# A change to a kernel

A Trainium2 kernel in raw Bass. Each change is traced through the code before it is run; then its result is given, and at the end why.

## The inputs

From the reference program:

~~~python
kernel_name = 'mk_gnn_resnorm_d2_gnn_r32_1cd0ec'
~~~

The reference program's inputs, by name, type and shape:

~~~text
x: float32 [3125, 128]
src: int32 [100000]
dst: int32 [100000]
edge_weight: float32 [100000]
L0_gnn_Ws: float32 [2, 128, 128]
L0_gnn_bs: float32 [2, 128]
L0_gnn_Wn: float32 [2, 128, 128]
L0_gnn_bn: float32 [2, 128]
L0_gnn_Wa: float32 [2, 256]
L0_gnn_ba: float32 [2]
L0_gnn_gamma: float32 [2, 128]
L0_gnn_beta: float32 [2, 128]
L1_gnn_kernel: float32 [128, 128]
L1_gnn_bias: float32 [128]
~~~

## The kernel

This version passes the check below. Parts that the changes do not touch are left out, as marked.

~~~python
from contextlib import ExitStack
import concourse.bass as bass
from concourse import mybir
ALU = mybir.AluOpType
ACT = mybir.ActivationFunctionType
AX = mybir.AxisListType
F32 = mybir.dt.float32
F16 = mybir.dt.float16
BF16 = mybir.dt.bfloat16
I32 = mybir.dt.int32
I16 = mybir.dt.int16
U8 = mybir.dt.uint8
EPS_NORM = 1e-5
EPS_SCORE = 1e-6
SCALE = float(1 << 15)
BOUND = (60000.0 + 4095.0 / 256) / SCALE
ROUND = float(3 << 22)
def gnn_kernel(nc, x, src, dst, edge_weight, Ws, bs, Wn, bn, Wa, ba, gamma, beta, kernel1, bias1, out):
    N, D = x.shape
    E = src.shape[0]
    L = Ws.shape[0]
    P = 125
    T = N // P
# ... lines 24 to 26 left out
    PER_BANK = 4
    BANKFULS = -(-T // PER_BANK)
    NW = D + 2
    ONE, B = D, D + 1
    WIN = 2
    GW = 25
    KEYS = WIN * T
    COLS = -(-N // (WIN * P))
    GROUPS = -(-N // (WIN * GW))
    SLOTS = 128
    HV = 128
# ... lines 38 to 41 left out
    SPLIT = [(0, 9), (9, 17), (17, 25)]
    CW = COLS * P * WIN
    GC = GW * WIN
    JT = 5
    JC = JT * P
    NJ = T // JT
    READY = [-(-(j + 1) * JC // GC) for j in range(NJ)]
    RING = 4
    def span(q):
        return range(q * PER_BANK, min(T, (q + 1) * PER_BANK))
    CHUNKS = L * NJ
    STEPS = [(c, r) for c in range(NJ) for r in range(T)]
    EARLY = 5 * PER_BANK
    STEPS += [(c, r) for rs in (range(EARLY), range(EARLY, T)) for c in (NJ, NJ + 1) for r in rs]
    STEPS += [(c, r) for c in range(NJ + 2, CHUNKS) for r in range(T)]
# ... lines 57 to 63 stand in the diff
        n = READY[j + 1] - READY[j]
        for k in range(n):
            COUNT_AT[READY[j] + k] = j * T + int((k + 0.5) * 22 / n)
    def pieces_of(q, l):
# ... lines 68 to 70 left out
    PIECES, NODE_AT, PIECE_BANK = [], [], []
# ... lines 72 to 79 left out
    for q, at in ((0, 46), (1, 71), (2, 96)):
        for k, kind in enumerate(pieces_of(q, 1)):
            place(at + 2 * k + (k > 0), (kind, q, 1), 7)
    for q, at in ((3, 119), (5, 146)):
        for k, kind in enumerate(pieces_of(q, 1)):
            for r in (q, q + 1):
                if kind in pieces_of(r, 1):
                    place(at + 2 * k + (k > 0) + r - q, (kind, r, 1), (7, 6, 5, 4)[(2 * k + r - q) % 4])
# ... lines 88 to 96 stand in the diff
    def by_scalar(piece):
        return piece[0] in ("turn", "logit", "last", "parts")
    PIECE_NO = {p: i for i, p in enumerate(PIECES)}
    def copied_count(piece):
        scalar = by_scalar(piece)
        return sum(by_scalar(p) == scalar for p in PIECES[:PIECE_NO[piece] + 1])
    V_PARTS = [(3, "den"), (4, "sums"), (9, "residual"), (10, "stats"), (11, "spread"), (17, "gamma"), (18, "beta")]
    V_OUTER = [(19, "again"), (20, "stats2"), (21, "spread2"), (24, "norm2")]
    S_PARTS = [(7, "gelu"), (15, "norm")]
    def parts_after(n, table, outer=()):
# ... lines 107 to 112 left out
    with ExitStack() as ctx:
        def sb(name, shape, dt=F32):
            return ctx.enter_context(nc.sbuf_tensor(name, shape, dt))
        def sem(name):
            return ctx.enter_context(nc.semaphore(name))
        ps = ctx.enter_context(nc.psum_tensor("ps", [128, 8, 512], F32))
        xs = sb("xs", [P, T, D])
        xa = sb("xa", [128, T * D])
        nb = sb("nb", [128, T * NW])
# ... lines 122 to 125 left out
        wpairs = sb("weight_pairs", [128, COLS * 5 * GW, 2, 2], F16)
        hot = sb("hot", [128, 2 * GW * (HV + KEYS)], F16)
# ... lines 128 to 151 left out
        hcur = sb("hcur", [P, 2, 2, D])
# ... lines 153 to 167 left out
        accT = xa[:, 0:N]
        accum = xa[0:P, 0:T * D].rearrange("p (t d) -> p t d", d=D)
        NB = [a[0:P, 0:T * NW].rearrange("p (t d) -> p t d", d=NW) for a in (nb, nb2)]
        KW = nb[:, 0:2 * KEYS * GW].bitcast(F16).rearrange("q (s w j k) -> q s w j k", s=2, w=GW, j=2)
# ... lines 172 to 178 stand in the diff
        flat = arena[:]
        class Carve:
            def __init__(self):
                self.at = 0
            def __call__(self, parts, n):
# ... lines 184 to 196 left out
        both_e = cut(P, K)
        parts_e = cut(P, K).bitcast(F16).rearrange("p (k j) -> p k j", j=2)
        above = cut(P, (COLS * P + 1) // 2).bitcast(F16)[:, 0:COLS * P]
        rise = cut(P, (T + 2) // 2).bitcast(F16)[:, 0:T + 1]
# ... lines 201 to 207 stand in the diff
        cut = Carve()
        src_i = cut(P, K).bitcast(I32)
        dst_i = cut(P, K).bitcast(I32)
# ... lines 211 to 286 left out
        A_hot = sem("C_onehots_ready")
        A_bank = sem("C_banks_ready")
        A_ev = sem("C_banks_copied")
        B_s = sem("scores_ready")
        B_p = sem("counted_scores_ready")
        B_mm = sem("attention_steps_done")
        B_ev = sem("sums_copied")
        pre_gelu = sem("pre_gelu_ready")
        gelu_ok = sem("gelu_ready")
        spread_ok = sem("deviations_ready")
        spread2_ok = sem("outer_deviations_ready")
        aggr_ok = sem("means_and_variances_ready")
        root_ok = sem("inverse_roots_ready")
        norm_ok = sem("rows_normalised")
        new_x = sem("features_ready")
        v_chain = sem("vector_chain_of_chunks")
# ... lines 303 to 309 stand in the diff
        C_ev = sem("W_banks_copied")
        C_t = sem("W_transposes_ready")
        C_tev = sem("W_transposes_copied")
        C_h = sem("h_rows_copied")
        C_o = sem("out_products_ready")
        C_add = sem("out_products_added")
# ... lines 316 to 337 left out
        tiles = "(t p) d -> p t d"
        ROWS = ((0, 112), (112, P))
# ... lines 340 to 343 left out
        PART_HALVES = ((0, 8), (8, COLS))
# ... lines 345 to 365 left out
        LAST_G = GROUPS - 5 * LAST
        FREE_A, FREE_AEV = 4, 3
        FREE_B = RING
        FREE_C, FREE_CEV, FREE_T, FREE_TEV, FREE_O, FREE_ADD = 4, 3, 14, 2, 7, 7
        BUILD_BANK = (4, 5, 6)
# ... lines 371 to 378 stand in the diff
                column(i * 2 + 4, 0, 5, 3)
            for s in range(3 + 2 * ((LAST - 3) // 2), LAST):
                column(s, s % 2, 5, 3)
            column(LAST, LAST % 2, LAST_G, 3)
        def behind_items(ks):
# ... lines 384 to 398 left out
        def products_in(ng, g):
            at, found = -1, []
            for kind, a, b in column_items(ng):
                if kind == "build":
                    at = a
# ... lines 404 to 411 left out
        def general_loads(sp, l):
            if l == 0:
                sp.wait_ge(A_ev, 3 * READY[0] + FREE_AEV)
                sp.dma_start(src_i, src.rearrange("(p k) -> p k", k=K)).then_inc(g_in, 16)
# ... lines 416 to 422 stand in the diff
                sp.dma_start(a_table.rearrange("(o n) d -> o (n d)", o=1), ab[0:1, 0:N]).then_inc(tab, 16)
            else:
                wait_units(sp, units_by(L))
                sp.dma_start(h_table.rearrange(tiles, p=P), so[:]).then_inc(tab, 16)
            sp.wait_ge(tab, 32 * (l + 1) if l < L else 32 * L + 16)
        @block.sync
        def _(sp):
            by_k = "(p k) -> p k"
            for r0, r1 in ROWS:
                sp.dma_start(dst_e[r0:r1], dst.rearrange(by_k, k=K)[r0:r1]).then_inc(dst_in, 16)
            for r0, r1 in ((0, 112), (112, P - 1)):
                sp.dma_start(prev_e[1 + r0:1 + r1], dst[0:E - K].rearrange(by_k, k=K)[r0:r1]).then_inc(dst_in, 16)
            for r0, r1 in ROWS:
                sp.dma_start(src_e[r0:r1], src.rearrange(by_k, k=K)[r0:r1]).then_inc(src_in, 16)
            sp.wait_ge(src_in, 32)
            for r0, r1 in ROWS:
                sp.dma_start(xs[r0:r1], x.rearrange(tiles, p=P)[r0:r1]).then_inc(xs_in, 16)
            for r0, r1 in ROWS:
                sp.dma_start(wgt_e[r0:r1], edge_weight.rearrange(by_k, k=K)[r0:r1]).then_inc(wgt_in, 16)
# ... lines 442 to 446 left out
                sp.dma_start(gam[:, l, :], gamma[l].partition_broadcast(P)).then_inc(w_in[1], 16)
                sp.dma_start(bet[:, l, :], beta[l].partition_broadcast(P)).then_inc(w_in[1], 16)
            sp.dma_start(kern[:], kernel1).then_inc(w_in[1], 16)
# ... lines 450 to 462 stand in the diff
            for q in range(BANKFULS):
                t = span(q)
                sp.wait_ge(fin_ok, q + 1)
                for r0, r1 in ROWS:
                    sp.dma_start(out.rearrange(tiles, p=P)[r0:r1, t.start:t.stop, :], so[r0:r1, t.start:t.stop, :]).then_inc(out_ok, 16)
            sp.wait_ge(out_ok, 32 * BANKFULS)
# ... lines 469 to 476 left out
        def _(pool):
# ... lines 478 to 482 left out
            nc.gpsimd.iota(iota16[:], pattern=[[1, HV]], base=0, channel_multiplier=0, allow_small_or_imprecise_dtypes=True).then_inc(reps, 1)
            nc.gpsimd.memset(minus_mid[:], -(KEYS - 1) / 2).then_inc(half_ok, 1)
            nc.gpsimd.memset(minus_half[:], -0.5).then_inc(half_ok, 1)
            nc.gpsimd.memset(limit[:], KEYS * KEYS / 4).then_inc(half_ok, 1)
            pool.wait_ge(z_out, 32)
            pool.wait_ge(bidx_ok, 1)
            for c in range(COLS):
                pool.indirect_dma_start(near_z[:, c, :] if c < NEAR else far_z[:, c - NEAR, :], None, z_words,
                                        bass.IndirectOffsetOnAxis(bidx[:, c:c + 1], 0)).then_inc(near_in if c < NEAR else far_in, 16)
            pool.wait_ge(w_out, 32)
            for c in range(COLS):
                pool.indirect_dma_start(parts_w[:, c, :], None, w_words,
                                        bass.IndirectOffsetOnAxis(bidx[:, c:c + 1], 0)).then_inc(parts_in, 16)
            pool.wait_ge(half_ok, 3)
            fast = is_fast(pool)
            with pool.If(fast == 1):
                k = 0
                for n in range(NSTEPS + 1):
                    parts = parts_after(n, V_PARTS, V_OUTER) if n < NSTEPS else [("spread", CHUNKS - 1), ("spread2", CHUNKS - 1)]
# ... lines 502 to 505 left out
                for q in range(BANKFULS):
                    spread(pool, k + q, q % 2, len(span(q))).then_inc(y_ok, 1)
            with pool.If(fast == 0):
                uses = 0
                for l in range(PASSES):
                    pool.wait_ge(tab, 32 * (l + 1) if l < L else 32 * L + 16)
                    with pool.Fori(0, K) as k:
                        pool.wait_ge(g_idx[l], k * 2 + 2)
                        pool.wait_ge(g_msg[l], k + 1)
                        pool.sem_inc(g_go[l], 1)
                        if l < L:
                            pool.indirect_dma_start(rows, None, node_table, bass.IndirectOffsetOnAxis(gidx, 0)).then_inc(g_rows[l], 16)
                            pool.indirect_dma_start(a_dst, None, a_table, bass.IndirectOffsetOnAxis(aidx, 0)).then_inc(g_rows[l], 16)
                        else:
                            pool.indirect_dma_start(rows[:, 0:D], None, h_table, bass.IndirectOffsetOnAxis(gidx, 0)).then_inc(g_rows[l], 16)
# ... lines 521 to 523 left out
                for q in range(BANKFULS):
                    spread(pool, uses + q, q % 2, len(span(q))).then_inc(y_ok, 1)
        def wait_copied(eng, piece):
            eng.wait_ge(pc_sa if by_scalar(piece) else pc_sv, copied_count(piece))
        def count_group(pe, G):
            slot = G % 2
            pe.wait_ge(A_hot, G + 1)
            for i, (w0, w1) in enumerate(SPLIT):
                pe.wait_ge(A_ev, G * 3 + (i + 1))
                for w in range(w0, w1):
                    last = pe.matmul(ps[:, 4 + i, (w - w0) * KEYS:(w - w0 + 1) * KEYS], HI[:, slot, w, :],
                                     KEY[:, slot, w, :], start=True, stop=True)
                last.then_inc(A_bank, 1)
        def attention_step(pe, n):
            c, r = STEPS[n]
            nbl = NB[c // NJ]
            if n == FIRST_STEP[c]:
# ... lines 541 to 552 stand in the diff
            for k in range(JT):
                last = pe.matmul(ps[0:P, SUM_BANK[c] + k // 3, (k % 3) * (D + 1):(k % 3 + 1) * (D + 1)],
                                 SC[n % RING][:, k * P:(k + 1) * P], nbl[:, r, 0:D + 1],
                                 start=(r == 0 and k % 3 == 0), stop=False, skip_group_check=True)
            last.then_inc(B_mm, 1)
        def unit(pe, i):
# ... lines 559 to 579 left out
            else:
                c0, c1 = l
# ... lines 582 to 588 left out
        def bank_free(pe, i):
            b = PIECE_BANK[i]
            before = [k for k in range(i) if PIECE_BANK[k] == b]
            if before:
                wait_copied(pe, PIECES[before[-1]])
            elif b in BUILD_BANK:
                pe.wait_ge(A_ev, 3 * GROUPS + FREE_AEV)
        def piece(pe, i):
# ... lines 597 to 599 left out
            if kind == "turn":
                pe.wait_ge(new_x, (l - 1) * NJ + t[-1] // JT + 1)
                for k in t:
                    last = pe.transpose(ps[:, b, (k - t[0]) * P:(k - t[0] + 1) * P], xs[:, k, :], ident[0:P, 0:P])
            elif l:
                wait_copied(pe, ("turn", q, l))
# ... lines 606 to 612 left out
            if kind == "parts":
                if q == 0:
                    pe.wait_ge(parts_in, 16 * COLS)
                c0, c1 = PART_HALVES[q % 2]
# ... lines 617 to 627 left out
            if kind == "self":
                for m, k in enumerate(t[2:]):
                    last = pe.matmul(ps[0:P, b, m * D:(m + 1) * D], xT[:, k * P:(k + 1) * P], wideS[:, l, :], start=True, stop=True)
            if kind == "last":
# ... lines 632 to 644 stand in the diff
                for i, at in enumerate(NODE_AT):
# ... lines 646 to 663 stand in the diff
                for r in span(q):
                    last = pe.transpose(ps[0:P, bank, (r % PER_BANK) * P:(r % PER_BANK + 1) * P],
                                        W[par][:, r, k * P:(k + 1) * P], ident[0:P, 0:P])
                last.then_inc(C_t, 1)
            def product(sp, par, q, ks, turned):
                pe.wait_ge(C_tev, turned)
                if q == 0:
                    pe.wait_ge(C_h, sp + 1)
                pe.wait_ge(C_add, sp * 7 + (FREE_ADD + (q - 2 if q >= 3 else (0, -2, -1)[q])))
                n = len(span(q)) * P
                for k in range(ks):
                    last = pe.matmul(ps[:, OUT_BANK[q % 3], 0:n], hcur[:, par, k, :],
                                     WT[k][:, q * PER_BANK:q * PER_BANK + len(span(q)), :].rearrange("p r c -> p (r c)"),
                                     start=(k == 0), stop=(k == ks - 1))
                last.then_inc(C_o, 1)
# ... lines 679 to 694 stand in the diff
            pe.wait_ge(pc_sa, copied_count(("last", BANKFULS - 1, 2)))
            columns_loop(pe, column)
            def back(q):
                pe.wait_ge(C_add, LAST * 7 + q + 1 + FREE_ADD)
                if q == 0:
                    pe.wait_ge(C_ev, LAST * 15 + 3 * LAST_G + FREE_CEV)
                elif q >= 3:
# ... lines 702 to 714 left out
        def general_products(pe, l):
# ... lines 716 to 724 left out
            pe.sem_inc(g_used[l], 1)
# ... lines 726 to 729 left out
        def _(pe):
# ... lines 731 to 764 left out
            pe.sem_inc(A_bank, FREE_A)
# ... lines 766 to 789 left out
        def turned(q):
            t = span(q)
            return xT[:, t.start * P:t.stop * P]
        def bank_of_turned(q):
            return ps[:, q % 4, 0:len(span(q)) * P]
        def count_copies(act, G):
# ... lines 796 to 803 stand in the diff
            if l and r % PER_BANK == 0:
                wait_copied(act, ("mixed", r // PER_BANK, 1))
            if l and r == 0:
                wait_copied(act, ("logit", ((j + 1) * JT - 1) // PER_BANK, 1))
            act.wait_ge(B_mm, n + 1)
            nc.scalar.activation(SC[n % RING], ab[:, j * JC:(j + 1) * JC], ACT.Sigmoid, bias=NB[l][:, r, B:B + 1]).then_inc(B_s, 1)
        def scalar_part(act, kind, c):
            l, j = c // NJ, c % NJ
            if kind == "gelu":
                act.wait_ge(pre_gelu, c + 1)
                u = accum[:, j * JT:(j + 1) * JT, :]
                nc.scalar.activation(u, u, ACT.Gelu).then_inc(gelu_ok, 1)
                return
            act.wait_ge(spread_ok, c + 1)
            for k in range(JT):
                t = j * JT + k
                last = nc.scalar.activation(xs[:, t, :], xs[:, t, :], ACT.Identity, bias=nmr[:, c % 2, k:k + 1], scale=rstd[:, c % 2, k:k + 1])
            last.then_inc(norm_ok, 1)
        def copy_unit(act, i):
# ... lines 823 to 827 left out
            if kind == "last":
                t = span(q)
                nc.scalar.copy(so[:, t.start:t.stop, :], ps[0:P, b, 0:len(t) * D].rearrange("p (t d) -> p t d", d=D)).then_inc(un_sa, 1)
            elif kind == "logit":
                n = len(span(q)) * P
                nc.scalar.activation(ab[:, q * PER_BANK * P:q * PER_BANK * P + n], ps[0:P, b, 0:n], ACT.Identity, bias=ba_b[:, l:l + 1]).then_inc(un_sa, 1)
# ... lines 834 to 840 left out
        def copy_piece(act, i):
# ... lines 842 to 844 left out
            if kind == "parts":
                copy_edges(b, 0, 2 + q // 2, *PART_HALVES[q % 2]).then_inc(pc_sa, 1)
            elif kind == "turn":
                nc.scalar.copy(xT[:, t[0] * P:t[0] * P + n], ps[:, b, 0:n]).then_inc(pc_sa, 1)
            elif kind == "logit":
                nc.scalar.activation(ab[:, t[0] * P:t[0] * P + n], ps[0:P, b, 0:n], ACT.Identity, bias=ba_b[:, l:l + 1]).then_inc(pc_sa, 1)
            else:
# ... lines 852 to 859 stand in the diff
                for kind, c in parts_after(n, S_PARTS):
                    scalar_part(act, kind, c)
                for i, at in enumerate(NODE_AT):
# ... lines 863 to 919 stand in the diff
        def output_rows(act):
            for q in range(BANKFULS):
                act.wait_ge(y_ok, q + 1)
                for k, t in enumerate(span(q)):
                    last = nc.scalar.activation(so[:, t, :], so[:, t, :], ACT.Identity, bias=nmr[:, q % 2, k:k + 1], scale=rstd[:, q % 2, k:k + 1])
                last.then_inc(fin_ok, 1)
        @block.scalar
        def _(act):
            act.dma_start(wideN[:, 0, 0:D], Wn[0]).then_inc(w_in[0], 16)
            act.dma_start(wa2[:, 0, :], Wa[0, D:2 * D].partition_broadcast(D)).then_inc(w_in[0], 16)
            act.dma_start(wa1[:, 0:1], Wa[0, 0:D].unsqueeze(1)).then_inc(w_in[0], 16)
            for r0, r1 in ROWS:
                act.dma_start(biasN[r0:r1, 0, 0:D], bn[0].partition_broadcast(r1 - r0)).then_inc(w_in[0], 16)
            act.dma_start(ba_b[:, 0:1], ba[0:1].partition_broadcast(P)).then_inc(w_in[0], 16)
            act.dma_start(wideS[:, 0, :], Ws[0]).then_inc(w_in[0], 16)
            for r0, r1 in ROWS:
                act.dma_start(biasS[r0:r1, 0, :], bs[0].partition_broadcast(r1 - r0)).then_inc(w_in[0], 16)
            by_rows = "(p b) w -> p (b w)"
            act.wait_ge(z_ok, 1)
            for r0, r1 in ROWS:
                act.dma_start(z_table.rearrange(by_rows, b=T)[r0:r1], both_e[r0:r1]).then_inc(z_out, 16)
            act.dma_start(wideN[:, 1, 0:D], Wn[1]).then_inc(wide1_in, 16)
            act.dma_start(wa2[:, 1, :], Wa[1, D:2 * D].partition_broadcast(D)).then_inc(wide1_in, 16)
            act.dma_start(wa1[:, 1:2], Wa[1, 0:D].unsqueeze(1)).then_inc(wide1_in, 16)
            for r0, r1 in ROWS:
                act.dma_start(biasN[r0:r1, 1, 0:D], bn[1].partition_broadcast(r1 - r0)).then_inc(wide1_in, 16)
            def features_copied(l):
                for q in range(1, BANKFULS, 2):
                    act.wait_ge(xt_ps, l * BANKFULS + q + 1)
                    nc.scalar.copy(turned(q), bank_of_turned(q)).then_inc(xt_sa, 1)
            features_copied(0)
            act.wait_ge(bound_ok, 1)
            nc.scalar.activation(parts_e[:, :, 0], bounded, ACT.Copy, scale=SCALE).then_inc(parts_ok, 1)
            act.wait_ge(rest_ok, 1)
            nc.scalar.copy(parts_e[:, :, 1], rest).then_inc(parts_ok, 1)
            act.wait_ge(parts_ok, 2)
            for r0, r1 in ROWS:
                act.dma_start(w_table.rearrange(by_rows, b=T)[r0:r1], parts_e.rearrange("p k j -> p (k j)").bitcast(F32)[r0:r1]).then_inc(w_out, 16)
# ... lines 958 to 996 left out
            with act.If(fast == 0):
                for l in range(PASSES):
# ... lines 999 to 1002 left out
                    if l < L:
# ... lines 1004 to 1006 left out
                        for j in range(NJ):
                            act.wait_ge(g_pre, l * NJ + j + 1)
# ... lines 1009 to 1011 left out
        def onehot_of(to, a, G, n):
            at = pairs[:, a, 2 * GW * G:2 * GW * (G + 1)] if isinstance(G, int) else pairs[:, a, bass.ds(G * (2 * GW), 2 * GW)]
            return nc.vector.tensor_tensor(to.rearrange("q w (v u) -> q w v u", u=2),
                                           at.rearrange("q (w u) -> q w u", u=2).unsqueeze(2).to_broadcast([128, GW, n // 2, 2]),
                                           iota16[:, 0:n].rearrange("q (v u) -> q v u", u=2).unsqueeze(1).to_broadcast([128, GW, n // 2, 2]),
                                           ALU.is_equal)
        def count_onehots(dve, G):
            dve.wait_ge(A_bank, G * 3 + 1)
            onehot_of(HI[:, G % 2], 0, G, HV)
            onehot_of(KEY[:, G % 2], 1, G, KEYS).then_inc(A_hot, 1)
        def product(dve, n):
            c, r = STEPS[n]
            j = c % NJ
# ... lines 1025 to 1031 stand in the diff
            marks[0] += 1
        def marked(dve):
            dve.wait_ge(v_chain, marks[0])
        def sums_of(c):
            parts = []
# ... lines 1037 to 1040 left out
        def vector_part(dve, kind, c):
            l, j = c // NJ, c % NJ
            t0 = j * JT
            y, u = xs[:, t0:t0 + JT, :], accum[:, t0:t0 + JT, :]
            if kind == "den":
                dve.wait_ge(B_mm, END[c] + FREE_B)
# ... lines 1047 to 1050 left out
            elif kind == "sums":
                marked(dve)
                if l == 0:
                    dve.wait_ge(pc_sv, copied_count(("self", (t0 + JT - 1) // PER_BANK, 0)))
                else:
                    dve.wait_ge(pc_sv, copied_count(("mixed" if j == NJ - 1 else "self", min((t0 + JT - 1) // PER_BANK, BANKFULS - 1), 1)))
                for sums, scores, t, n in sums_of(c):
                    for k in range(n):
                        last = nc.vector.scalar_tensor_tensor(accum[:, t + k, :], sums[:, k, :], den[:, t + k:t + k + 1], so[:, t + k, :],
                                                              ALU.mult, ALU.add)
                last.then_inc(pre_gelu, 1)
                dve.sem_inc(B_ev, 1)
            elif kind == "residual":
                dve.wait_ge(gelu_ok, c + 1)
                dve.wait_ge(xs_in, 32)
                mark(nc.vector.tensor_tensor(y, y, u, ALU.add))
            elif kind in ("stats", "stats2"):
                marked(dve)
                for k in range(JT):
# ... lines 1070 to 1076 left out
            elif kind == "norm2":
                dve.wait_ge(spread2_ok, c - NJ + 1)
                for k in range(JT):
                    last = nc.vector.tensor_scalar(y[:, k, :], y[:, k, :], mv[:, c % 2, k, 0:1], rstd[:, c % 2, k:k + 1], ALU.subtract, ALU.mult)
                last.then_inc(new_x, 1)
# ... lines 1082 to 1084 left out
            elif kind == "beta":
                marked(dve)
                last = nc.vector.tensor_tensor(y, y, bet[:, l, :].unsqueeze(1).to_broadcast([P, JT, D]), ALU.add)
                if l == 0:
                    last.then_inc(new_x, 1)
                else:
# ... lines 1091 to 1098 stand in the diff
            mark(last)
            marked(dve)
            nc.vector.tensor_scalar(veps[:, b, 0:n], mv[:, b, 0:n, 1], EPS_NORM, None, ALU.add)
            nc.vector.tensor_scalar(nmean[:, b, 0:n], mv[:, b, 0:n, 0], -1.0, None, ALU.mult).then_inc(aggr_ok, 1)
        def copy_products(dve, i):
# ... lines 1104 to 1116 left out
            elif kind == "mixed":
                wide(0, t[-1], 1)
                last = own(NW, t[0], min(2, len(t)))
# ... lines 1120 to 1131 stand in the diff
                    if at + 2 == n and not by_scalar(PIECES[i]):
                        copy_products(dve, i)
        def output_of(dve, q, sums, mark, marked):
            t, n = span(q), len(span(q))
# ... lines 1136 to 1142 left out
            if q >= 2:
                dve.wait_ge(fin_ok, q - 1)
            aggregate(dve, q % 2, n, mark, marked)
        def last_onehots(dve):
# ... lines 1147 to 1160 stand in the diff
                dve.wait_ge(C_o, sp * 7 + (q + 1 + FREE_O))
                dve.wait_ge(C_add, sp * 7 + (q + 1))
                nc.vector.tensor_tensor(part, part, ps[:, OUT_BANK[q % 3], 0:n], ALU.add).then_inc(C_add, 1)
            def column(s, par, ng, behind):
                for g in range(ng):
                    build(s * 5 + g, (par + g) % 2)
                    if g and behind > 1:
                        for q in products_in(ng, g - 1):
                            add(s - 1, q)
                    if g == 0 and behind > 2:
                        for q in products_in(5, 4):
                            add(s - 2, q)
# ... lines 1173 to 1202 left out
        def general_sums(dve, l):
# ... lines 1204 to 1233 left out
            with dve.Fori(0, K) as k:
                nc.vector.tensor_copy(gidx, g_i[:, bass.ds(k, 1)]).then_inc(g_idx[l], 1)
                nc.vector.tensor_copy(aidx, dst_i[:, bass.ds(k, 1)]).then_inc(g_idx[l], 1)
                dve.wait_ge(g_used[l], k + 1)
                nc.vector.tensor_scalar(oh_row, iota_f[0:P, 0:P], row[:, bass.ds(k, 1)], None, ALU.is_equal).then_inc(g_hot[l], 1)
                nc.vector.tensor_scalar(oh_blk, iota_f[0:P, 0:T], blk[:, bass.ds(k, 1)], None, ALU.is_equal).then_inc(g_hot[l], 1)
                dve.wait_ge(g_hot[l], k * 2 + 2)
                nc.vector.tensor_tensor(onehot, oh_row.unsqueeze(1).to_broadcast([P, T, P]), oh_blk.unsqueeze(2).to_broadcast([P, T, P]),
                                        ALU.mult).then_inc(g_oh[l], 1)
                if l < L:
                    dve.wait_ge(g_score[l], k + 1)
                    nc.vector.tensor_scalar(oh_s, oh_blk, score, None, ALU.mult)
                    nc.vector.tensor_scalar(msg, rows[:, 0:D], score, None, ALU.mult).then_inc(g_msg[l], 1)
                else:
                    dve.wait_ge(g_rows[l], k * 16 + 16)
                    nc.vector.tensor_scalar(msg, rows[:, 0:D], wgt[:, bass.ds(k, 1)], None, ALU.mult).then_inc(g_msg[l], 1)
            dve.wait_ge(g_used[l], K + 1)
            if l == L:
                for q in range(BANKFULS):
                    n = len(span(q))
                    sums = ps[0:P, q, 0:n * D].rearrange("p (t d) -> p t d", d=D)
# ... lines 1255 to 1262 left out
            for j in range(NJ):
                y, u = xs[:, j * JT:(j + 1) * JT, :], accum[:, j * JT:(j + 1) * JT, :]
                link(nc.vector.tensor_tensor(u, u, den[:, j * JT:(j + 1) * JT].unsqueeze(2).to_broadcast([P, JT, D]), ALU.mult))
                nc.vector.tensor_tensor(u, u, so[:, j * JT:(j + 1) * JT, :], ALU.add).then_inc(g_pre, 1)
                dve.wait_ge(g_gelu, l * NJ + j + 1)
                dve.wait_ge(xs_in, 32)
                link(nc.vector.tensor_tensor(y, y, u, ALU.add))
                link(normalise(j))
# ... lines 1271 to 1277 stand in the diff
        g_steps = [0]
        g_spreads = [0]
        @block.vector
        def _(dve):
# ... lines 1282 to 1299 left out
            nc.vector.scalar_tensor_tensor(both_e, dst_e, float(N), src_e, ALU.mult, ALU.add).then_inc(z_ok, 1)
# ... lines 1301 to 1306 left out
            dve.sem_inc(consts, 1)
# ... lines 1308 to 1313 left out
            nc.vector.tensor_scalar(bidx[:], bidx_f[:], float(LASTB), float(BLOCK), ALU.min, ALU.mult).then_inc(bidx_ok, 1)
# ... lines 1315 to 1326 left out
            def copy_units(units):
                for kind, q, l in units:
# ... lines 1329 to 1332 left out
                    if kind == "wide":
                        t0, n, m, to, bias = 3 * q, min(3, T - 3 * q), NW, NB[0], biasN
                    else:
                        t0, n, m, to, bias = q * PER_BANK, len(span(q)), D, so, biasS
# ... lines 1337 to 1400 left out
~~~

## The check

Each version is built for the chip and then run in the instruction-level simulator with its race detector on. The run must end, and the outputs must be finite and agree with the reference within bounds. A version can fail by a data race, a semaphore race, a deadlock, NaN or inf, wrong values, a read of memory that it has not written, or a refusal by the build. The simulator fills memory that was never written with NaN and refuses most reads of bytes that still belong to an earlier tile.

## Change 1, to the kernel above

~~~diff
--- before.py
+++ after.py
@@ -57,7 +57,7 @@
     NSTEPS = len(STEPS)
     FIRST_STEP = [min(n for n, s in enumerate(STEPS) if s[0] == c) for c in range(CHUNKS)]
     END = [max(n for n, s in enumerate(STEPS) if s[0] == c) + 1 for c in range(CHUNKS)]
-    SUM_BANK = [0, 2, 0, 2, 0, 2, 0, 4, 0, 2]
+    SUM_BANK = [0, 2, 0, 2, 0, 2, 0, 2, 0, 2]
     STEP_OF = {s: n for n, s in enumerate(STEPS)}
     COUNT_AT = {}
     for j in range(NJ - 1):
@@ -88,9 +88,13 @@
     for q, at in ((0, 196), (1, 202), (2, 226)):
         place(at, ("turn", q, 2), 7)
         place(at + 3, ("last", q, 2), 7)
-    ENDING = [("sums", CHUNKS - 1), ("build", 0), ("turn", 3, 2), ("residual", CHUNKS - 1), ("build", 1), ("last", 3, 2),
-              ("outer", CHUNKS - 1), ("build", 2), ("again", CHUNKS - 1), ("turn", 4, 2), ("last", 4, 2), ("build", 3), ("turn", 5, 2), ("last", 5, 2),
-              ("build", 4), ("turn", 6, 2), ("last", 6, 2)]
+    KEY_STEP = (128, 150, 186, 204, 224)
+    BUILD_STEP = (177, 179, 193, 211, 231)
+    ENDING = [("sums", CHUNKS - 1), ("column", 0), ("column", 1), ("gelu", CHUNKS - 1), ("product", 0), ("build", 5), ("column", 2), ("product", 1),
+              ("residual", CHUNKS - 1), ("turn", 3, 2), ("last", 3, 2), ("column", 3), ("product", 2), ("norm", CHUNKS - 1), ("build", 6),
+              ("column", 4), ("product", 3), ("outer", CHUNKS - 1), ("turn", 4, 2), ("last", 4, 2), ("column", 5), ("product", 4), ("build", 7),
+              ("again", CHUNKS - 1), ("column", 6), ("turn", 5, 2), ("last", 5, 2), ("product", 5), ("build", 8), ("turn", 6, 2), ("last", 6, 2),
+              ("product", 6), ("build", 9)]
     for item in ENDING:
         if item[0] in ("turn", "last"):
             place(NSTEPS, item, 7)
@@ -172,7 +176,6 @@
         HI = hot[:, 0:2 * GW * HV].rearrange("q (s w v) -> q s w v", s=2, v=HV)
         KEY = hot[:, 2 * GW * HV:].rearrange("q (s w v) -> q s w v", s=2, v=KEYS)
         x_in = hot[:].bitcast(F32)[0:P, 0:T * D].rearrange("p (t d) -> p t d", d=D)
-        x_tail = nb[0:P, 2 * KEYS * GW:2 * KEYS * GW + JC // P * D].rearrange("p (t d) -> p t d", d=D)
         ident16 = score_bufs[:, 0:64].bitcast(BF16)
         identh = nb2[:, 2 * COLS * SLOTS - NEAR * SLOTS:2 * COLS * SLOTS - NEAR * SLOTS + 64].bitcast(F16)
         SC = [score_bufs[:, j * JC:(j + 1) * JC] for j in range(RING)]
@@ -201,7 +204,17 @@
         halves = cut(P, 2 * T).rearrange("p (a b) -> p a b", a=2)
         near_q = cut(P, NEAR * SLOTS).rearrange("p (c e) -> p c e", c=NEAR)
         below = cut(P, COLS * T).rearrange("p (c b) -> p c b", b=T)
-        C = flat[0:P, 0:-(-T * CW // 4)].bitcast(U8)[:, 0:T * CW].rearrange("p (r c) -> p r c", r=T)
+        C_WORDS = -(-T * JC // 4)
+        C_WIDE = [JC] * (NJ - 1) + [GROUPS * GC - (NJ - 1) * JC]
+        counts = [flat[0:P, j * C_WORDS:j * C_WORDS + -(-T * w // 4)].bitcast(U8)[:, 0:T * w].rearrange("p (r c) -> p r c", r=T)
+                  for j, w in enumerate(C_WIDE)]
+        spare = (NJ - 1) * C_WORDS + -(-T * C_WIDE[-1] // 4)
+        assert spare + JT * D <= 20352
+        slot1 = GW * HV // 2
+        x_of = [hot[:].bitcast(F32)[0:P, slot1:slot1 + JT * D], hot[:].bitcast(F32)[0:P, slot1 + JT * D:slot1 + 2 * JT * D],
+                flat[0:P, spare:spare + JT * D], hot[:].bitcast(F32)[0:P, slot1:slot1 + JT * D],
+                nb[0:P, 2 * KEYS * GW:2 * KEYS * GW + JT * D]]
+        x_of = [v.rearrange("p (t d) -> p t d", d=D) for v in x_of]
         cut = Carve()
         W = [cut(P, T * 2 * P).rearrange("p (r c) -> p r c", r=T) for _ in range(2)]
         WT = [cut(P, T * P).rearrange("p (r q) -> p r q", r=T) for _ in range(2)]
@@ -303,7 +316,7 @@
         pc_ps = sem("pieces_ready")
         pc_sv = sem("pieces_copied_by_vector")
         pc_sa = sem("pieces_copied_by_scalar")
-        x0_in = sem("input_reloaded")
+        x0_in = [sem(f"input_reloaded{j}") for j in range(NJ)]
         C_hot = sem("W_onehots_ready")
         C_key = sem("W_keys_ready")
         C_bank = sem("W_banks_ready")
@@ -371,8 +384,8 @@
         TURN_BANK = (0, 1)
         OUT_BANK = (7, 2, 3)
         BACK_BANK = (4, 5, 6)
+        FIRST_BANK = (2, 3)
         def columns_loop(eng, column):
-            column(1, 1, 5, 1)
             column(2, 0, 5, 2)
             with eng.Fori(0, (LAST - 3) // 2) as i:
                 column(i * 2 + 3, 1, 5, 3)
@@ -416,7 +429,7 @@
                 sp.dma_start(dst_i, dst.rearrange("(p k) -> p k", k=K)).then_inc(g_in, 16)
                 sp.dma_start(wgt, edge_weight.rearrange("(p k) -> p k", k=K)).then_inc(g_in, 16)
                 sp.dma_start(bias_rows, bias1.partition_broadcast(P)).then_inc(g_in, 16)
-                sp.dma_start(x_in, x.rearrange(tiles, p=P)).then_inc(x0_in, 16)
+                sp.dma_start(x_in, x.rearrange(tiles, p=P)).then_inc(x0_in[0], 16)
             if l < L:
                 wait_units(sp, units_by(l))
                 sp.dma_start(node_table.rearrange(tiles, p=P), NB[0]).then_inc(tab, 16)
@@ -450,13 +463,17 @@
             sp.dma_start(bi1[:], bias1.unsqueeze(1)).then_inc(w_in[1], 16)
             fast = is_fast(sp)
             with sp.If(fast == 1):
-                sp.wait_ge(A_bank, 3 * GROUPS + FREE_A)
-                early = T - JT
-                for r0, r1 in ROWS:
-                    sp.dma_start(x_in[r0:r1, 0:early, :], x.rearrange(tiles, p=P)[r0:r1, 0:early, :]).then_inc(x0_in, 16)
+                def reload(j):
+                    for r0, r1 in ROWS:
+                        sp.dma_start(x_of[j][r0:r1], x.rearrange(tiles, p=P)[r0:r1, j * JT:(j + 1) * JT, :]).then_inc(x0_in[j], 16)
+                reload(2)
                 sp.wait_ge(B_mm, END[NJ - 1] + FREE_B)
-                for r0, r1 in ROWS:
-                    sp.dma_start(x_tail[r0:r1], x.rearrange(tiles, p=P)[r0:r1, early:T, :]).then_inc(x0_in, 16)
+                reload(4)
+                sp.wait_ge(C_bank, 3 * 2 + FREE_C)
+                reload(0)
+                reload(1)
+                sp.wait_ge(new_x, NJ + 1)
+                reload(3)
             with sp.If(fast == 0):
                 for l in range(PASSES):
                     general_loads(sp, l)
@@ -541,12 +558,6 @@
                 before = [b for b in range(c) if SUM_BANK[b] == SUM_BANK[c]]
                 if before:
                     pe.wait_ge(B_ev, before[-1] + 1)
-                if SUM_BANK[c] == 4:
-                    for i, p in enumerate(PIECES):
-                        if PIECE_BANK[i] in (4, 5):
-                            last_of = p
-                    pe.wait_ge(pc_sv, copied_count(("mixed", BANKFULS - 1, 1)))
-                    pe.wait_ge(pc_sa, copied_count(("logit", BANKFULS - 1, 1)))
             if c >= NJ and r % PER_BANK == 0:
                 wait_copied(pe, ("mixed", r // PER_BANK, 1))
             pe.wait_ge(B_p, n + 1)
@@ -632,13 +643,33 @@
                 for m, k in enumerate(t):
                     last = pe.matmul(ps[0:P, b, m * D:(m + 1) * D], xT[:, k * P:(k + 1) * P], kern[:], start=True, stop=True)
             last.then_inc(pc_ps, 1)
+        def early_slot(G):
+            return 1 if G == 1 else 0
+        def build(pe, G, slot, i):
+            w0, w1 = SPLIT[i]
+            pe.wait_ge(C_hot, G + 1)
+            pe.wait_ge(C_ev, G * 3 + (i + 1))
+            for w in range(w0, w1):
+                for j in range(2):
+                    last = pe.matmul(ps[:, BUILD_BANK[i], (w - w0) * KEYS:(w - w0 + 1) * KEYS], HI[:, slot, w, :],
+                                     KW[:, slot, w, j, :], start=(j == 0), stop=(j == 1))
+            last.then_inc(C_bank, 1)
         def attention_products(pe):
             pe.wait_ge(w_in[L - 1], LOADS[L - 1])
             pe.wait_ge(wide_ok, L)
             wait_units(pe, len(UNITS) - 1)
             pe.sem_inc(B_mm, FREE_B)
+            pe.sem_inc(C_bank, FREE_C)
             for n in range(NSTEPS):
                 attention_step(pe, n)
+                for G, at in enumerate(BUILD_STEP):
+                    if at == n:
+                        if G == 0:
+                            pe.wait_ge(A_ev, 3 * GROUPS + FREE_AEV)
+                            pe.wait_ge(pc_sv, copied_count(("mixed", BANKFULS - 1, 1)))
+                            pe.wait_ge(pc_sa, copied_count(("logit", BANKFULS - 1, 1)))
+                        for i in range(3):
+                            build(pe, G, early_slot(G), i)
                 for G, at in COUNT_AT.items():
                     if at == n:
                         count_group(pe, G)
@@ -646,18 +677,8 @@
                     if at == n:
                         piece(pe, i)
         def last_products(pe):
-            pe.sem_inc(C_bank, FREE_C)
             pe.sem_inc(C_t, FREE_T)
             pe.sem_inc(C_o, FREE_O)
-            def build(G, slot, i):
-                w0, w1 = SPLIT[i]
-                pe.wait_ge(C_hot, G + 1)
-                pe.wait_ge(C_ev, G * 3 + (i + 1))
-                for w in range(w0, w1):
-                    for j in range(2):
-                        last = pe.matmul(ps[:, BUILD_BANK[i], (w - w0) * KEYS:(w - w0 + 1) * KEYS], HI[:, slot, w, :],
-                                         KW[:, slot, w, j, :], start=(j == 0), stop=(j == 1))
-                last.then_inc(C_bank, 1)
             def turn(par, q, k, evacs, n, bank):
                 pe.wait_ge(C_ev, evacs)
                 pe.wait_ge(C_tev, n + 1)
@@ -679,16 +700,34 @@
             def column(s, par, ng, behind):
                 for kind, a, b in column_items(ng):
                     if kind == "build":
-                        build(s * 5 + a, (par + a) % 2, b)
+                        build(pe, s * 5 + a, (par + a) % 2, b)
                     elif kind == "turn":
                         turn(1 - par, a, b, s * 15 + FREE_CEV, (s - 1) * 14 + (2 * a + b), TURN_BANK[b])
                     else:
                         product(s - 1, 1 - par, a, 2, (s - 1) * 14 + (2 * a + 2 + FREE_TEV))
-            pe.wait_ge(B_ev, CHUNKS - 2)
+            def first_column_product(q):
+                pe.wait_ge(C_tev, 2 * q + 2 + FREE_TEV)
+                if q == 0:
+                    pe.wait_ge(C_h, 1)
+                    pe.wait_ge(B_ev, CHUNKS)
+                elif q >= 2:
+                    pe.wait_ge(C_add, FREE_ADD + q - 1)
+                n = len(span(q)) * P
+                for k in range(2):
+                    last = pe.matmul(ps[:, FIRST_BANK[q % 2], 0:n], hcur[:, 0, k, :],
+                                     WT[k][:, q * PER_BANK:q * PER_BANK + len(span(q)), :].rearrange("p r c -> p (r c)"),
+                                     start=(k == 0), stop=(k == 1))
+                last.then_inc(C_o, 1)
+            pe.wait_ge(B_ev, CHUNKS - 1)
             for item in ENDING:
                 if item[0] == "build":
                     for i in range(3):
-                        build(item[1], item[1] % 2, i)
+                        build(pe, item[1], item[1] % 2, i)
+                elif item[0] == "column":
+                    for k in range(2):
+                        turn(0, item[1], k, 15 + FREE_CEV, 2 * item[1] + k, TURN_BANK[k])
+                elif item[0] == "product":
+                    first_column_product(item[1])
                 elif item[0] in ("turn", "last"):
                     piece(pe, PIECE_NO[item])
             pe.wait_ge(B_ev, CHUNKS)
@@ -796,8 +835,21 @@
             for i, (w0, w1) in enumerate(SPLIT):
                 act.wait_ge(A_bank, G * 3 + (i + 1 + FREE_A))
                 n = (w1 - w0) * WIN
-                nc.scalar.copy(C[:, :, G * GC + WIN * w0:G * GC + WIN * w0 + n],
-                               ps[0:P, 4 + i, 0:n * T].rearrange("p (c r) -> p r c", r=T)).then_inc(A_ev, 1)
+                sums = ps[0:P, 4 + i, 0:n * T].rearrange("p (c r) -> p r c", r=T)
+                c0 = G * GC + WIN * w0
+                j = min(c0 // JC, NJ - 1)
+                here = n if j == NJ - 1 else min(n, (j + 1) * JC - c0)
+                last = nc.scalar.copy(counts[j][:, :, c0 - j * JC:c0 - j * JC + here], sums[:, :, 0:here])
+                if here < n:
+                    last = nc.scalar.copy(counts[j + 1][:, :, 0:n - here], sums[:, :, here:n])
+                last.then_inc(A_ev, 1)
+        def build_copy(act, G, g, par, i):
+            w0, w1 = SPLIT[i]
+            act.wait_ge(C_bank, G * 3 + (i + 1 + FREE_C))
+            n = (w1 - w0) * WIN
+            c0 = g * GC + WIN * w0
+            nc.scalar.activation(W[par][:, :, c0:c0 + n], ps[0:P, BUILD_BANK[i], 0:n * T].rearrange("p (c r) -> p r c", r=T), ACT.Copy,
+                                 scale=1.0 / SCALE).then_inc(C_ev, 1)
         def attention_score(act, n):
             c, r = STEPS[n]
             l, j = c // NJ, c % NJ
@@ -852,8 +904,14 @@
                 nc.scalar.copy(so[:, t[0]:t[-1] + 1, :], ps[0:P, b, 0:len(t) * D].rearrange("p (t d) -> p t d", d=D)).then_inc(pc_sa, 1)
         def attention_scores(act):
             wait_units(act, len(UNITS) - 1)
+            act.sem_inc(C_ev, FREE_CEV)
             for n in range(NSTEPS):
                 attention_score(act, n)
+                for G, at in enumerate(BUILD_STEP):
+                    if at + 3 == n:
+                        act.wait_ge(B_p, max(END[NJ], END[NJ + 1]))
+                        for i in range(3):
+                            build_copy(act, G, G, 0, i)
                 for G, at in COUNT_AT.items():
                     if at + 3 == n:
                         count_copies(act, G)
@@ -863,57 +921,49 @@
                     if at + 3 == n and by_scalar(PIECES[i]):
                         copy_piece(act, i)
         def last_copies(act):
-            act.sem_inc(C_ev, FREE_CEV)
             act.sem_inc(C_tev, FREE_TEV)
-            def build(G, g, par, i):
-                w0, w1 = SPLIT[i]
-                act.wait_ge(C_bank, G * 3 + (i + 1 + FREE_C))
-                n = (w1 - w0) * WIN
-                c0 = g * GC + WIN * w0
-                nc.scalar.activation(W[par][:, :, c0:c0 + n], ps[0:P, BUILD_BANK[i], 0:n * T].rearrange("p (c r) -> p r c", r=T), ACT.Copy,
-                                     scale=1.0 / SCALE).then_inc(C_ev, 1)
             def turn(sp, q, k, n, bank):
                 act.wait_ge(C_t, n + (1 + FREE_T))
                 act.wait_ge(C_o, sp * 7 + (q + 1))
                 m = len(span(q))
                 nc.scalar.copy(WT[k][:, q * PER_BANK:q * PER_BANK + m, :],
                                ps[0:P, bank, 0:m * P].rearrange("p (r c) -> p r c", c=P)).then_inc(C_tev, 1)
-            def rows_of_h(s, par, ks, behind):
-                if behind > 1:
+            def rows_of_h(s, par, ks):
+                if not isinstance(s, int) or s > 1:
                     act.wait_ge(C_o, s * 7)
-                else:
-                    act.wait_ge(pc_sa, copied_count(("last", BANKFULS - 1 if behind else 0, 2)))
                 h = so[:, bass.ds(s * 2, ks), :] if not isinstance(s, int) else so[:, 2 * s:2 * s + ks, :]
                 nc.scalar.copy(hcur[:, par, 0:ks, :], h).then_inc(C_h, 1)
             def first_product(q):
                 n = len(span(q)) * P
                 act.wait_ge(C_o, q + 1 + FREE_O)
-                nc.scalar.activation(accT[:, q * PER_BANK * P:q * PER_BANK * P + n], ps[:, OUT_BANK[q % 3], 0:n], ACT.Identity,
+                nc.scalar.activation(accT[:, q * PER_BANK * P:q * PER_BANK * P + n], ps[:, FIRST_BANK[q % 2], 0:n], ACT.Identity,
                                      bias=bi1[:]).then_inc(C_add, 1)
             def column(s, par, ng, behind):
-                rows_of_h(s, par, 2 if ng == 5 else 1, behind)
+                rows_of_h(s, par, 2 if ng == 5 else 1)
                 act.wait_ge(C_t, s * 14)
                 for kind, a, b in column_items(ng):
                     if kind == "build":
-                        build(s * 5 + a, a, par, b)
+                        build_copy(act, s * 5 + a, a, par, b)
                     elif kind == "turn":
                         turn(s - 1, a, b, (s - 1) * 14 + (2 * a + b), TURN_BANK[b])
-                    elif behind == 1 and a:
-                        first_product(a - 1)
-                if behind == 1:
-                    first_product(BANKFULS - 1)
             act.wait_ge(B_p, NSTEPS)
-            rows_of_h(0, 0, 2, 0)
+            act.wait_ge(pc_sa, copied_count(("last", 0, 2)))
+            rows_of_h(0, 0, 2)
+            rows_of_h(1, 1, 2)
             for item in ENDING:
                 if item[0] == "build":
                     for i in range(3):
-                        build(item[1], item[1], 0, i)
+                        build_copy(act, item[1], item[1] - 5, 1, i)
+                elif item[0] == "column":
+                    for k in range(2):
+                        turn(0, item[1], k, 2 * item[1] + k, TURN_BANK[k])
+                elif item[0] == "product":
+                    first_product(item[1])
                 elif item[0] in ("turn", "last"):
                     copy_piece(act, PIECE_NO[item])
-                elif item[0] == "sums":
-                    scalar_part(act, "gelu", item[1])
-                elif item[0] == "residual":
-                    scalar_part(act, "norm", item[1])
+                elif item[0] in ("gelu", "norm"):
+                    scalar_part(act, item[0], item[1])
+            act.wait_ge(pc_sa, copied_count(("last", BANKFULS - 1, 2)))
             columns_loop(act, column)
             for q in range(BANKFULS):
                 turn(LAST, q, 0, LAST * 14 + q, TURN_BANK[q % 2])
@@ -1025,7 +1075,7 @@
             if c < NJ and r == 0:
                 dve.wait_ge(A_ev, 3 * READY[j] + FREE_AEV)
             dve.wait_ge(B_s, n + 1)
-            nc.vector.tensor_tensor(SC[n % RING], SC[n % RING], C[:, r, j * JC:(j + 1) * JC], ALU.mult).then_inc(B_p, 1)
+            nc.vector.tensor_tensor(SC[n % RING], SC[n % RING], counts[j][:, r, 0:JC], ALU.mult).then_inc(B_p, 1)
         marks = [0]
         def mark(ins):
             ins.then_inc(v_chain, 1)
@@ -1091,8 +1141,8 @@
                     mark(last)
             elif kind == "again":
                 marked(dve)
-                dve.wait_ge(x0_in, 64)
-                mark(nc.vector.tensor_tensor(y, y, x_tail if j == NJ - 1 else x_in[:, t0:t0 + JT, :], ALU.add))
+                dve.wait_ge(x0_in[j], 32)
+                mark(nc.vector.tensor_tensor(y, y, x_of[j], ALU.add))
         def aggregate(dve, b, n, mark, marked):
             for k in range(n):
                 last = nc.vector.bn_aggr(mv[:, b, k, :], stats[:, k, :])
@@ -1120,12 +1170,36 @@
             else:
                 last = own(0, t[2], len(t) - 2)
             last.then_inc(pc_sv, 1)
+        def build_keys(dve, G, slot):
+            onehot_of(KEY[:, slot], 1, G, KEYS).then_inc(C_key, 1)
+        def weighted_keys(dve, G, slot):
+            dve.wait_ge(C_key, G + 1)
+            at = wpairs[:, G * GW:(G + 1) * GW] if isinstance(G, int) else wpairs[:, bass.ds(G * GW, GW)]
+            nc.vector.tensor_tensor(KW[:, slot].rearrange("q w j (v u) -> q w j v u", u=2),
+                                    KEY[:, slot].rearrange("q w (v u) -> q w v u", u=2).unsqueeze(2).to_broadcast([128, GW, 2, KEYS // 2, 2]),
+                                    at.unsqueeze(3).to_broadcast([128, GW, 2, KEYS // 2, 2]),
+                                    ALU.mult).then_inc(C_hot, 1)
+        def early_build(dve, n):
+            for G, at in enumerate(KEY_STEP):
+                if at == n:
+                    if G == 0:
+                        dve.wait_ge(A_bank, 3 * GROUPS + FREE_A)
+                        dve.wait_ge(B_mm, END[NJ - 1] + FREE_B)
+                        dve.wait_ge(pc_sa, copied_count(("parts", 3, 0)))
+                    elif G >= 2:
+                        dve.wait_ge(C_bank, (1 if G == 2 else G) * 3 + FREE_C)
+                    build_keys(dve, G, early_slot(G))
+                if at + 2 == n:
+                    onehot_of(HI[:, early_slot(G)], 0, G, HV)
+                if at + 4 == n:
+                    weighted_keys(dve, G, early_slot(G))
         def attention_weights(dve):
             for n in range(NSTEPS):
                 for G, at in COUNT_AT.items():
                     if max(at - 1, 0) == n:
                         count_onehots(dve, G)
                 product(dve, n)
+                early_build(dve, n)
                 for kind, c in parts_after(n, V_PARTS, V_OUTER):
                     vector_part(dve, kind, c)
                 for i, at in enumerate(NODE_AT):
@@ -1147,14 +1221,9 @@
             dve.sem_inc(C_add, FREE_ADD)
             def build(G, slot):
                 dve.wait_ge(C_bank, G * 3 + 1)
-                onehot_of(KEY[:, slot], 1, G, KEYS).then_inc(C_key, 1)
+                build_keys(dve, G, slot)
                 onehot_of(HI[:, slot], 0, G, HV)
-                dve.wait_ge(C_key, G + 1)
-                at = wpairs[:, G * GW:(G + 1) * GW] if isinstance(G, int) else wpairs[:, bass.ds(G * GW, GW)]
-                nc.vector.tensor_tensor(KW[:, slot].rearrange("q w j (v u) -> q w j v u", u=2),
-                                        KEY[:, slot].rearrange("q w (v u) -> q w v u", u=2).unsqueeze(2).to_broadcast([128, GW, 2, KEYS // 2, 2]),
-                                        at.unsqueeze(3).to_broadcast([128, GW, 2, KEYS // 2, 2]),
-                                        ALU.mult).then_inc(C_hot, 1)
+                weighted_keys(dve, G, slot)
             def add(sp, q):
                 n = len(span(q)) * P
                 part = accT[:, q * PER_BANK * P:q * PER_BANK * P + n]
@@ -1271,7 +1340,7 @@
                 link(nc.vector.tensor_tensor(y, y, gam[:, l, :].unsqueeze(1).to_broadcast([P, JT, D]), ALU.mult))
                 link(nc.vector.tensor_tensor(y, y, bet[:, l, :].unsqueeze(1).to_broadcast([P, JT, D]), ALU.add))
                 if l == L - 1:
-                    dve.wait_ge(x0_in, 16)
+                    dve.wait_ge(x0_in[0], 16)
                     link(nc.vector.tensor_tensor(y, y, x_in[:, j * JT:(j + 1) * JT, :], ALU.add))
                     link(normalise(j))
                 dve.sem_inc(g_x, 1)
~~~

### Trace

1. Hunks in order.
 - `SUM_BANK[7]` changes from 4 to 2.
 - `ENDING` is rewritten; `KEY_STEP` and `BUILD_STEP` are new.
 - `x_tail` goes.
 - `C` becomes five `counts` views in the arena; `x_of` gives five homes for the reloaded input.
 - `x0_in` becomes a list.
 - `FIRST_BANK = (2, 3)` is new and `columns_loop` loses column 1.
 - SP reloads per chunk.
 - PE loses the bank-4 wait, gains builds 0..4 during attention, and runs column 0's turns and products in `ENDING`.
 - ACT gets split count copies, early build copies, and an earlier `C_ev` credit.
 - DVE reads `counts[j]` and `x_of[j]`, and builds keys early.

2. Constants. NJ = 5 and JT = 5 give T = 25 and N = 3125. KEYS = 50, COLS = 13, GROUPS = 63, GC = 50, JC = 625, READY = 13, 25, 38, 50, 63. `STEPS` has 250 entries: layer 0 is 0..124; chunks 5 and 6 end at 170 and 175; chunks 7, 8, 9 end at 200, 225, 250. The four-tile banks and the 20352 assert fit D = 128.

3. `SUM_BANK[7]`: chunk 7 shares banks 2 and 3 with chunk 5 and starts at step 175, waiting for `B_ev` >= 6. Can DVE reach chunk 5's "sums" without step 175? Its offset of 4 from 170 is about step 174. Even if product 178 had to come first, score 178 needs `B_mm` >= 179, which with FREE_B = 4 is 175 completed steps. No cycle. Chunk 9 needs chunk 7's sums, near 204, and starts at 225. The removed wait served banks 4 and 5 only.

4. `counts`: C_WORDS = ceil(15625/4) = 3907. The views start at words 0, 3907, 7814, 11721, 15628; the last is 650 wide and 4063 words, ending at 19691. The spare view ends at 20331, below 20352. Group 12 has c0 = 600, 618, 634. The second piece has n = 16 and here = 7, then nine columns go to `counts[1][:, :, 0:9]`. Group 62 starts at 3100, offset 600 in `counts[4]`, and ends at 650. Only the last of two ACT copies increments `A_ev`; the ScalarE queue is strict FIFO in the Trainium skill's PSUM page, and both copies run on that one engine before the increment. READY guards remain valid.

5. W over counts. `W[0]` is words 0..6250, over counts 0 and 1. Early `build_copy` waits for `B_p` >= max(170, 175); chunks 5 and 6 are the last readers. Chunk 7 reads from 7814. `W[1]` (6250..12500) and `WT` (12500..18750) are first written after `act.wait_ge(B_p, NSTEPS)`. Neither reaches the spare view at 19691.

6. Early HI, KEY, KW. G = 0 at step 128 waits for all count matmuls (`A_bank` 193), `B_mm` 129, and the parts copies. KW takes nb words 0..2500; layer 0's readers of nb precede `B_mm` 129. Slots are 0, 1, 0, 0, 0. G = 2 waits for `C_bank` 7 (build 0), G = 3 for 13 (builds 0..2), G = 4 for 16 (builds 0..3). In `ENDING`, G = 5 waits for 16, and slot 1 was last used by G = 1; G = 6 waits for 19, so build 4 has left slot 0. Each KEY read waits for `C_key`, as a Vector read-after-write needs.

7. Early builds on PE at 177, 179, 193, 211, 231. Build 1 needs build 0's copies, made by ACT at n = 180. Score 180 needs `B_mm` 181, or 177 real steps, already done before PE stops at 179. No deadlock. Banks 4 to 6: could a `self` piece placed after ("mixed", 6, 1) still be uncopied? DVE copies such pieces around step 155, and PE has waited for `B_p` >= 178, set by later products on the same DVE queue. Closed. Key steps 186, 204, 224 precede their builds.

8. Reloads in HI slot 1. HI slot 1 is words 1600..3200; `x_of[0]` is 1600..2240 and `x_of[1]` 2240..2880. SP waits for `C_bank` 10 = 4 + 6, so builds 0 and 1 are complete; builds 2..4 use slot 0. `x_of[3]` reuses 1600..2240 after `new_x` >= 6, which is chunk 5's "norm2", behind its "again". Chunk 8's "again" is near 244, before build 5 rewrites HI slot 1 on DVE. Each pair of DMAs gives 32 on its own semaphore, which is what DVE waits for. Chunk 5's "again" near 189 needs builds at 177 and 179, so progress holds.

9. `x_of[4]` is nb words 2500..3140, of 3250. It follows `B_mm` 129 and does not meet KW.

10. `x_of[2]`: `reload(2)` has no wait beyond `is_fast(sp)`. The arena also serves the setup cuts (`near_q`, `below`). Are they dead when the flag is visible? The carve offsets, K, NEAR and the body of `is_fast` are left out. The old `C` reached word 20313 but was written only after one-hots. This remains an open risk; the printed lines show no overlap.

11. `ENDING` on PE. `B_ev` >= 9 frees banks 0 and 1 (chunk 8) for turns. Product 0 waits for `B_ev` >= 10 before writing bank 2, which chunk 9 held. Turns wait for `C_ev` 18 = 3 + 15. Turn n waits for `C_tev` n + 1, that is turn n - 2 in the same bank copied, since two are credited (n - 1 copies). Product q waits for 2q + 4, both turns copied. Product q >= 2 waits for `C_add` 7 + q - 1, the copy of product q - 2 in that bank. Build 5 waits for `C_ev` 16 + i, the copy of build 4 in that bank.

12. `ENDING` on ACT. `rows_of_h` for 0 and 1 reads `so` tiles 0..3, all from ("last", 0, 2), which it waits for. `first_product` writes `accT`, which overlays `accum`. Chunk 9 uses words 2560..3200 there. Product 5 is the first to reach them (2500..3000) and comes after "norm", which waits for `spread_ok`, behind "residual". Earlier chunks' residuals lie before product 249 on DVE. Gelu precedes residual, and no engine waits on an item behind it: DVE has sums, build 5, residual; ACT has columns, gelu, product 0, build 5.

13. Column 2 onward. PE product(1, ...) needs `C_h` 2 (given) and `C_add` 14 (seven first products). ACT's `rows_of_h(2)` waits for `C_o` 14 and `W[0]` waits for `C_t` 28, column 0 fully turned. DVE's adds for column 1 wait for `C_add` 8 + q, the first product of that q. Bank 7 is freed by the `("last", 6, 2)` wait. DVE's own `ENDING` loop is left out; it already skips items such as "turn", so new kinds need only be skipped likewise, which cannot be checked.

14. Weighing. No printed line leads to a failure. The riskiest new access is `reload(2)` into the arena behind only the fast flag; the closing lines are left out. The riskiest printed access, `reload(3)` over `x_of[0]`, is closed by `sp.wait_ge(new_x, NJ + 1)`. A pass is forecast, with a race over the spare words as the alternative.

Verdict before the run: it passes the check (chance of passing: 69 in 100).

### Result

The version failed with a data race.

~~~text
PsumBankConflict: PSUM bank conflict (core 0): PE WRITE(ps) and the earlier DVE READ(ps) both use PSUM bank 2, partitions 0-31, and nothing orders them: the earlier instruction is DVE instruction #773 and engine PE is only synchronized with DVE instructions through #770.
Prior Instruction I-10946 : DVE TensorScalarPtr out=[dt.float32@xa_set+2816:[[3200, 125], [1, 128]]] in=[dt.float32@ps_set+1282:[[4096, 125], [1, 128]], dt.float32@den_set+22:[[25, 125], [1, 1]], dt.float32@so_set+2816:[[3200, 125], [1, 128]]] op0=AluOpType.mult reverse0=False op1=AluOpType.add reverse1=False apply_transpose=False is_tensor_scalar_addr=False is_scalar_tensor_tensor=True is_tensor_tensor_scan=False negate_second_output=False 
Current Instruction I-4585 :  PE Matmult wait:S[sums_copied]>=10 out=[dt.float32@ps_set+1024:[[4096, 128], [1, 500]]] in=[dt.float32@arena_set+12500:[[20352, 125], [1, 500]], dt.float32@hcur_set:[[512, 125], [1, 128]]] start_tensor_calc=True stop_tensor_calc=False tile_size=(128, 128) tile_position=(0, 0) 
~~~

## Trying a fix

PE's first column product writes bank 2 after `sums_copied` >= 10, but is ordered behind DVE only through #770; #773 still reads bank 2. Its offset 1282 is 1024 + 2 * 129 and its output is tile 22: chunk 9's "sums". There `last.then_inc(pre_gelu, 1)` marks completion, whereas `dve.sem_inc(B_ev, 1)` is a sequencer increment that may fire while the reads run. Attention steps are safe because their `B_p` wait follows a later DVE product. Likewise `B_p` 250 covers chunk 8 before the turns. The added `pe.wait_ge(B_ev, CHUNKS)` in `first_column_product` has no such cover. Product 0 needs a completion signal for chunk 9's last read; `pre_gelu` at `CHUNKS` supplies it, also for product 1 in bank 3, without changing the other `B_ev` uses.

~~~diff
--- before.py
+++ after.py
@@ -710,5 +710,5 @@
                 if q == 0:
                     pe.wait_ge(C_h, 1)
-                    pe.wait_ge(B_ev, CHUNKS)
+                    pe.wait_ge(pre_gelu, CHUNKS)
                 elif q >= 2:
                     pe.wait_ge(C_add, FREE_ADD + q - 1)
~~~

`pre_gelu` reaches 10 only when the last of chunk 9's sums completes, and the DVE queue completes its earlier reads first, so banks 2 and 3 are free. Chunk 9's den and sums on DVE wait for `B_mm` of step 249 and for DVE's own earlier work, nothing from product 0 on, so no cycle arises. Product 0 of column 1 waits for all seven first copies, which covers the switch to `OUT_BANK`. The remaining risk is a later fault in the rewritten ending or its left-out DVE loop. Chance of passing: 82 in 100.

The patched version passed the check.

The run confirms that waiting on the last sum's completion clears the bank 2 conflict; the patched version was not run on a chip. The patch cures the fault. Product 0, which writes bank 2 alone, now also waits for chunk 9's last two sums, which read bank 3; that small overlap would have been safe. The standalone `dve.sem_inc(B_ev, 1)` remains. Its waits at `FIRST_STEP[c]` and at `CHUNKS - 1` still rely on PE's `B_p` waits, so moving them to `pre_gelu` would be sturdier.

## Why change 1 failed

The rule comes from the Trainium skill's PSUM page: a sequencer increment can fire while earlier engine instructions are in flight, so a completion signal belongs on the producing instruction or on a drain.

Before the change, the bank 2 product lay behind `pe.wait_ge(pc_sa, copied_count(("last", BANKFULS - 1, 2)))`, whose turned features depend on chunk 9's finished sums.

By that page a chip is exposed too: overlapping accesses raise `PSUM_COLLISION` and spoil data. That run was not made.

The trace in hindsight. Step 11 went wrong: "Product 0 waits for `B_ev` >= 10 before writing bank 2, which chunk 9 held." It took the count as proof that the reads had completed and never looked at how `B_ev` is incremented. Beside it stand `last.then_inc(pre_gelu, 1)` and the separate `dve.sem_inc(B_ev, 1)`, which shows the difference before any run.

Step 3 leaned on `B_ev` >= 6 in the same way. There the conclusion holds for another reason: `pe.wait_ge(B_p, n + 1)` follows, and product 175 likely comes after chunk 5's sums on DVE, since the body of `parts_after` is left out, and it increments at completion. Step 11's "`B_ev` >= 9 frees banks 0 and 1 (chunk 8) for turns" is the same misreading, and its conclusion is saved by the `B_p` wait of step 249.

In the failing version product 1, into bank 3, likely had a second wait that product 0 lacked: build 5 before it waits for `C_hot`, which by the order of `ENDING` DVE raises after the sums. DVE's own loop over `ENDING` is left out.

Step 10's worry about `reload(2)` was not a fault the check found: the patched version leaves that code as it was. Step 14 named the wrong riskiest access, and its "No printed line leads to a failure" is false: the wait before product 0 and the standalone increment are both printed.

To carry over. When a change moves a PSUM write forward past later waits, check that some remaining wait covers the last reader with an increment made at completion: on that reader, on a later instruction of the same in-order engine, or on a drain. A standalone `sem_inc` issued after the reader is not enough by itself.
